# A change to a kernel

A Trainium2 kernel in raw Bass. Each change is traced through the code before it is run; then its result is given, and at the end why.

## The inputs

From the reference program:

~~~python
kernel_name = 'mk_macaron_d2_jaxref_r8_4ea749'
~~~

The reference program's inputs, by name, type and shape:

~~~text
L0_attn_x: float32 [8, 256, 128]
L0_attn_time_decay: float32 [128]
L0_attn_time_first: float32 [128]
L0_attn_W_tm: float32 [128, 384]
L0_attn_g1: float32 [128]
L0_attn_b1: float32 [128]
L0_attn_tmk: float32 [1, 1, 128]
L0_attn_tmv: float32 [1, 1, 128]
L0_attn_tmr: float32 [1, 1, 128]
L0_attn_W_cm: float32 [128, 512]
L0_attn_W_cp: float32 [512, 128]
L0_attn_g2: float32 [128]
L0_attn_b2: float32 [128]
L0_attn_cmk: float32 [1, 1, 128]
L0_attn_cmr: float32 [1, 1, 128]
L0_ffn_w_router: float32 [128, 8]
L0_ffn_fc1_w: float32 [8, 128, 256]
L0_ffn_fc2_w: float32 [8, 128, 128]
L0_ffn_gate_w: float32 [128, 256]
L0_ffn_up_w: float32 [128, 256]
L0_ffn_down_w: float32 [256, 128]
L1_attn_W_in: float32 [256, 128]
L1_attn_W_dt: float32 [16, 128]
L1_attn_b_dt: float32 [16]
L1_attn_W_B: float32 [1024, 128]
L1_attn_W_C: float32 [1024, 128]
L1_attn_W_out: float32 [128, 128]
L1_attn_A_log: float32 [16]
L1_ffn_w12: float32 [8, 256, 128]
L1_ffn_w3: float32 [8, 128, 128]
L1_ffn_shared_w1: float32 [512, 128]
L1_ffn_shared_w2: float32 [512, 128]
L1_ffn_shared_w3: float32 [128, 512]
L1_ffn_router_w: float32 [8, 128]
L1_ffn_expert_bias: float32 [8]
~~~

## The kernel

This version passes the check below. Parts that the changes do not touch are left out, as marked.

~~~python
from contextlib import ExitStack
import concourse.bass as bass
# ... lines 3 to 8 stand in the diff
U32 = mybir.dt.uint32
P = 128
BATCH, SEQ = 8, 256
TOKENS = BATCH * SEQ
TILES = TOKENS // P
BT = 4
BLK = BT * P
NBLK = TILES // BT
# ... lines 17 to 19 left out
class Count:
    def __init__(self, sem):
        self.sem = sem
        self.base = 0
    def at(self, value):
        least = value if isinstance(value, int) else value.min_val
        assert least + self.base > 0
        return value + self.base
class FfnWeights:
    def __init__(self, sb, tag, shared):
        self.shared = shared
        self.units = shared + EXPERTS
        self.up = [sb(f"{tag}_up{s}", [P, self.units, 2, P], F32R) for s in ("hi", "lo")]
        self.down = [sb(f"{tag}_down{s}", [P, self.units, P], F32R) for s in ("hi", "lo")]
        self.router = [sb(f"{tag}_router{s}", [P, EXPERTS], F32R) for s in ("hi", "lo")]
# ... lines 35 to 44 left out
        for (shape, parts, hi, lo), raw, (count, total) in zip(self.jobs, self.raws, self.arrived):
# ... lines 46 to 51 left out
def split_hi(nc, act, c, job):
    (shape, parts, hi, lo), raw, (count, total) = job
    act.wait_ge(count.sem, count.at(total))
    nc.scalar.copy(hi, raw).then_inc(c["raw_hi"].sem, 1)
def split_lo(nc, dve, c, job, k):
    (shape, parts, hi, lo), raw, arrived = job
    dve.wait_ge(c["raw_hi"].sem, c["raw_hi"].at(k + 1))
    nc.vector.tensor_tensor(lo, raw, hi.bitcast(F32), ALU.subtract).then_inc(c["raw_lo"].sem, 1)
def three_pass(pe, out, weights, moving, start, stop):
    pe.matmul(out, weights[0], moving[0], start=start, stop=False)
    pe.matmul(out, weights[0], moving[1], start=False, stop=False)
    return pe.matmul(out, weights[1], moving[0], start=False, stop=stop)
class Start:
    def __init__(self, nc, c, norm, x, xt, ident, half):
        self.nc, self.c, self.norm, self.x, self.xt, self.ident, self.half = (
            nc, c, norm, x, xt, ident, half)
# ... lines 68 to 76 left out
    def scale(self, pool):
        c, norm = self.c, self.norm
        pool.wait_ge(c["moments"].sem, c["moments"].at(NBLK + 1))
        self.nc.gpsimd.tensor_scalar(norm["veps"][:], norm["moments"][:, :, 1], LN_EPS, None, ALU.add).then_inc(c["veps"].sem, 1)
        pool.wait_ge(c["veps"].sem, c["veps"].at(NBLK + 1))
        self.nc.gpsimd.tensor_tensor(norm["rstd"][:], norm["veps"][:], self.half[:, 0:BT], ALU.pow).then_inc(c["rstd"].sem, 1)
# ... lines 83 to 95 left out
    def high(self, act, bank):
        c = self.c
        act.wait_ge(c["xt"].sem, c["xt"].at(NBLK + 1))
        self.nc.scalar.copy(self.xt[0][:, 0:BLK], bank).then_inc(c["xhi"].sem, 1)
    def low(self, dve, bank):
        c = self.c
        dve.wait_ge(c["xhi"].sem, c["xhi"].at(NBLK + 1))
        self.nc.vector.tensor_tensor(self.xt[1][:, 0:BLK], bank, self.xt[0][:, 0:BLK].bitcast(F32),
                                     ALU.subtract).then_inc(c["xlo"].sem, 1)
def ffn_phase(nc, tag, counts, spare, sb, ps, x, xt, consts, w, softmax, expert_bias, gate_dram, norm,
# ... lines 106 to 121 left out
    with ExitStack() as ctx:
# ... lines 123 to 157 left out
        def _(pe):
            def up(n, u):
# ... lines 160 to 164 left out
                three_pass(pe, ps_a[:, u % 2], [t[:, u, 0] for t in w.up], xs, True, True).then_inc(c["a"].sem, 1)
                pe.wait_ge(c["p1"].sem, c["p1"].at(g - 1))
                three_pass(pe, ps_b[:, u % 2], [t[:, u, 1] for t in w.up], xs, True, True).then_inc(c["b"].sem, 1)
# ... lines 168 to 174 left out
            def head(n, step):
# ... lines 176 to 181 left out
                if step == 1:
# ... lines 183 to 185 left out
                    three_pass(pe, ps_l[0:EXPERTS, :], [t[:] for t in w.router], xs, True, True).then_inc(c["lg"].sem, 1)
                if step == 2:
                    pe.wait_ge(c["lgs"].sem, c["lgs"].at(n + 1))
                    pe.sem_inc(spare["pe"], 1)
# ... lines 190 to 196 left out
                                 consts["ident"][:]).then_inc(c["gt"].sem, 1)
# ... lines 198 to 266 left out
                    act.wait_ge(c["gt"].sem, c["gt"].at(n + 1))
# ... lines 268 to 483 left out
        def _(sp):
            def rows(n):
# ... lines 486 to 517 left out
def rwkv_phase(nc, counts, spare, sb, ps, x, xt, consts, w, v):
# ... lines 519 to 525 left out
    with ExitStack() as ctx:
        def tiles(name, shape, dt=F32):
            return [ctx.enter_context(sb(f"rw_{name}{h}", shape, dt)) for h in range(2)]
# ... lines 529 to 547 left out
        ba, bv, bc = ([ctx.enter_context(ps(f"rw_{n}{h}", [P, BLK], F32)) for h in range(2)] for n in ("ba", "bv", "bc"))
# ... lines 549 to 551 left out
        ident = consts["ident"]
# ... lines 553 to 707 left out
        def _(dve):
# ... lines 709 to 729 left out
            def mix(name, h, i):
                m = i * 2 + h
                q, bank, xp, dst = {"k": (0, ba, xpk, key), "v": (1, bv, xpv, val), "r": (2, bc, xpr, rg)}[name]
# ... lines 733 to 777 left out
            def blend2(h, m):
                dve.wait_ge(c["r_q2"].sem, c["r_q2"].at(m + 1))
                V.scalar_tensor_tensor(out=t2[h][:], in0=t1[h][:], scalar=0.5, in1=val[h][:],
                                       op0=ALU.mult, op1=ALU.add).then_inc(c["r_y"].sem, 1)
            def receptance(h, m):
                dve.wait_ge(c["r_y"].sem, c["r_y"].at(m + 1))
                dve.wait_ge(c["r_tr"].sem, c["r_tr"].at(m + 1))
                V.scalar_tensor_tensor(out=t1[h][:], in0=rg[h][:], scalar=1.0, in1=t2[h][:],
                                       op0=ALU.add, op1=ALU.mult).then_inc(c["r_ry"].sem, 1)
            def add_x(h, m):
                dve.wait_ge(c["r_ry"].sem, c["r_ry"].at(m + 1))
                V.scalar_tensor_tensor(out=mid(x2[h]), in0=t1[h][:], scalar=0.5, in1=mid(y0[h]),
                                       op0=ALU.mult, op1=ALU.add).then_inc(c["r_x2"].sem, 1)
            def wrap_x(h, m):
                dve.wait_ge(c["r_x2"].sem, c["r_x2"].at(m + 1))
                V.tensor_copy(x2[h][:, :, 0:1], x2[h][:, :, SEQ:T1]).then_inc(c["r_x2w"].sem, 1)
            def ln2_stats(h, m):
# ... lines 795 to 799 left out
                dve.sem_inc(spare["dve"], 1)
# ... lines 801 to 809 left out
            def low2(h, m):
                dve.wait_ge(c["r_zh2"].sem, c["r_zh2"].at(m + 1))
                V.tensor_tensor(blk(xt[1], m), zf[h][:], blk(xt[0], m).bitcast(F32), ALU.subtract).then_inc(c["r_zl2"].sem, 1)
                dve.wait_ge(c["r_xp2"].sem, c["r_xp2"].at(m + 1))
                V.scalar_tensor_tensor(out=xpr[h][:], in0=zf[h][:], scalar=v["cmr"], in1=xpr[h][:],
                                       op0=ALU.mult, op1=ALU.add).then_inc(c["r_rr"].sem, 1)
            def channel(i):
                for j in range(4):
                    for h in range(2):
# ... lines 819 to 821 left out
                        V.scalar_tensor_tensor(out=xpv[h][:], in0=(ba[h], bv[h])[j % 2][:], scalar=v["cmk"], in1=xpk[h][:],
                                               op0=ALU.mult, op1=ALU.add).then_inc(c["r_kx"].sem, 1)
# ... lines 824 to 830 left out
                for h in range(2):
                    dve.wait_ge(c["r_sh"].sem, c["r_sh"].at(slot(i, 3, h)))
                    V.tensor_tensor(slo[h][:, 1], sqs[h][1], shi[h][:, 1].bitcast(F32), ALU.subtract).then_inc(c["r_sl"].sem, 1)
            def gated(h, m):
                dve.wait_ge(c["r_vv"].sem, c["r_vv"].at((m - h) * 4 + (7 + h)))
                dve.wait_ge(c["r_tr2"].sem, c["r_tr2"].at(m + 1))
                V.scalar_tensor_tensor(out=t1[h][:], in0=rg[h][:], scalar=1.0, in1=seqs(bc[h]),
                                       op0=ALU.add, op1=ALU.mult).then_inc(c["r_g"].sem, 1)
                dve.wait_ge(c["r_g"].sem, c["r_g"].at(m + 1))
                V.scalar_tensor_tensor(out=t4[h][:], in0=t1[h][:], scalar=0.5, in1=mid(x2[h]),
                                       op0=ALU.mult, op1=ALU.add).then_inc(c["r_o"].sem, 1)
            def add_out(h, m):
                dve.wait_ge(c["r_ot"].sem, c["r_ot"].at(m + 1))
                xb = x[:, bass.ts(m, BT)]
                V.tensor_tensor(xb, tok((b1, b2)[h]), xb, ALU.add).then_inc(c["r_out"].sem, 1)
# ... lines 846 to 906 left out
        def _(pool):
            G = nc.gpsimd
            half = consts["minus_half"]
            def ln_scale(n):
                some = slice(n * BT, n * BT + BT)
                r, var, half = rs1[:, :, some], mom1[:, some, 1], consts["minus_half"][:, some]
                if n == 0:
                    pool.wait_ge(c["r_mom"].sem, c["r_mom"].at(1))
                pool.sem_inc(spare["pool"], 1)
                G.tensor_scalar(r[:, 0], var, LN_EPS, None, ALU.add).then_inc(c["r_c1"].sem, 1)
                pool.wait_ge(c["r_c1"].sem, c["r_c1"].at(3 * n + 1))
                G.tensor_tensor(r[:, 1], r[:, 0], half, ALU.pow)
                G.tensor_scalar(r[:, 2], r[:, 0], LN_EPS, None, ALU.mult).then_inc(c["r_c1"].sem, 1)
                pool.wait_ge(c["r_c1"].sem, c["r_c1"].at(3 * n + 2))
                G.tensor_tensor(r[:, 3], r[:, 2], var, ALU.add).then_inc(c["r_c1"].sem, 1)
                pool.wait_ge(c["r_c1"].sem, c["r_c1"].at(3 * n + 3))
                G.tensor_tensor(r[:, 4], r[:, 3], half, ALU.pow).then_inc(c["r_rs"].sem, 1)
            def below_max(h, m):
                pool.wait_ge(c["r_M"].sem, c["r_M"].at(m + 1))
                G.tensor_tensor(t2[h][:], key[h][:], mid(mx[h]), ALU.subtract).then_inc(c["r_dk"].sem, 1)
            def below_peak(h, m):
                pool.wait_ge(c["r_pm"].sem, c["r_pm"].at(m + 1))
                G.tensor_tensor(t2[h][:], key[h][:], t4[h][:], ALU.subtract).then_inc(c["r_a2"].sem, 1)
            def bonus(h, m):
                pool.wait_ge(c["r_bb"].sem, c["r_bb"].at(m + 1))
                G.tensor_tensor(t3[h][:], prev(bb[h]), key[h][:], ALU.subtract).then_inc(c["r_du"].sem, 1)
            def ln2_scale(h, m):
                r = rs[h]
                pool.wait_ge(c["r_mom2"].sem, c["r_mom2"].at(m + 1))
                pool.sem_inc(spare["pool"], 1)
                G.tensor_scalar(r[:, 0], mom[h][:, :, 1], LN_EPS, None, ALU.add).then_inc(c["r_c2"].sem, 1)
                pool.wait_ge(c["r_c2"].sem, c["r_c2"].at(m + 1))
                G.tensor_tensor(r[:, 1], r[:, 0], half[:, 0:BT], ALU.pow).then_inc(c["r_rs2"].sem, 1)
            def square_lo(i):
                for j in range(3):
                    for h in range(2):
                        pool.wait_ge(c["r_sh"].sem, c["r_sh"].at(slot(i, j, h)))
                        G.tensor_tensor(slo[h][:, j % 2], sqs[h][j % 2], shi[h][:, j % 2].bitcast(F32),
                                        ALU.subtract).then_inc(c["r_sl"].sem, 1)
# ... lines 946 to 959 left out
    for name in RWKV_SEMS:
        if name in once:
            c[name].base += once[name]
        else:
            c[name].base += per.get(name, 1) * NBLK
RWKV_SEMS = ("r_st r_mom r_rs r_tok r_tt r_y0 r_zf r_zh r_zl r_xp r_kvr r_k r_v r_r r_M r_dm r_dk r_d r_B r_ln r_bb r_pm "
             "r_a1 r_a2 r_e r_ev r_aa r_du r_tr r_th r_q r_q2 r_y r_ry r_x2 r_x2w r_t2 r_st2 r_mom2 r_rs2 r_tok2 r_t3 "
# ... lines 967 to 982 stand in the diff
        def tiles(name, shape, dt=F32):
            return [one(f"{name}{h}", shape, dt) for h in range(2)]
        u, xraw, zs = keep["u"], keep["xraw"], keep["zs"]
        stats, mom = one("stats", [P, TILES, 6]), one("mom", [P, TILES, 2])
        rs = one("rs", [P, 2, TILES])
        na = one("na", [P, TILES, HEADS])
        dt, dA = u, na
        dAp = [one("dA" + p, [P, TILES, HEADS], F32R) for p in ("hi", "lo")]
# ... lines 991 to 1002 stand in the diff
        ps_y = ctx.enter_context(ps("mb_y", [P, 4, P], F32))
        ps_t = (ps_d[0], ps_d[1], ps_yt, ps_y)
        ps_in = [ps_c[k].rearrange("p (t f) s -> p t (f s)", t=2) for k in range(2)]
        xn = sm[0]
        ps_sum = ps_y[:, 0:2].rearrange("p t (m h) -> p t m h", h=HEADS)
# ... lines 1008 to 1013 stand in the diff
            return t.rearrange("p (r j d) -> p r j d", j=4, d=HEAD_DIM)
        def turned(t):
            return t.rearrange("p (j r d) -> p r j d", j=4, d=HEAD_DIM)
        def spread(t):
# ... lines 1018 to 1025 stand in the diff
        def _(pe):
            def piece(h, m, k, bank):
                for j in range(4):
                    last = three_pass(pe, bank[:, j], [t[:, PIECES[k], bass.ts(j, P)] for t in w["bc"]],
# ... lines 1030 to 1054 stand in the diff
                    pe.wait_ge(c["m_yc"].sem, c["m_yc"].at(m))
                pe.wait_ge(c["m_sm"].sem, c["m_sm"].at(m * 8 + (2 * q + 2)))
                pe.wait_ge(c["m_off"].sem, c["m_off"].at(m * 4 + (q + 1)))
                for part in range(3):
                    for k in range(4):
# ... lines 1060 to 1067 stand in the diff
                pe.wait_ge(c["m_yc"].sem, c["m_yc"].at(m + 1))
                pe.wait_ge(c["m_out"].sem, c["m_out"].at(m))
                pe.wait_ge(c["m_ee"].sem, c["m_ee"].at(1))
                for part in range(3):
                    last = pe.transpose(ps_y[:, part], yt[:, part], ident[:])
                last.then_inc(c["m_sel"].sem, 1)
            def turn_y(h, m):
                pe.wait_ge(c["m_yt"].sem, c["m_yt"].at(m + 1))
                for t in range(2):
                    last = pe.transpose(ps_y[:, t], ytok[:, t], ident[:])
                last.then_inc(c["m_yT"].sem, 1)
            def project_out(h, m):
                pe.wait_ge(c["m_yl"].sem, c["m_yl"].at(m + 1))
                for t in range(2):
                    last = three_pass(pe, ps_y[:, 2 + t], [q[:, bass.ts(t, P)] for q in yT], [q[:] for q in w["out"]],
                                      True, True)
                last.then_inc(c["m_ow"].sem, 1)
            def section(h, m, first=False, more=True):
                for q in range(GROUPS):
                    decay(h, m, q)
                    products(h, m, q, 0, more)
                    if q == 1 and not first:
                        to_tokens(1 - h, m - 1)
                    if q:
                        outputs(h, m, q - 1)
                    elif not first:
                        outputs(1 - h, m - 1, GROUPS - 1)
                    products(h, m, q, 1, more)
# ... lines 1096 to 1102 stand in the diff
            def turn(n):
                pe.wait_ge(c["m_tok"].sem, c["m_tok"].at(n + 1))
                for t in range(BT):
                    last = pe.transpose(ps_t[n][:, t], xn[n % 2][:, t], ident[:])
                last.then_inc(c["m_t"].sem, 1)
            def project(k):
                if k % 2 == 0:
                    pe.wait_ge(c["m_xl"].sem, c["m_xl"].at(k // 2 + 1))
                if k >= 2:
                    pe.wait_ge(c["m_zs"].sem, c["m_zs"].at(k - 1))
                for t in range(2):
                    last = three_pass(pe, ps_in[k % 2][:, t, 0:2 * P + HEADS], [q[:, bass.ts(2 * k + t, P)] for q in xt],
                                      [q[:] for q in w["in"]], True, True)
                last.then_inc(c["m_pj"].sem, 1)
            for name, k in credit.items():
                pe.sem_inc(c[name].sem, k)
# ... lines 1119 to 1127 left out
            for k in range(4, 8):
                project(k)
            pe.wait_ge(c["raw_lo"].sem, c["raw_lo"].at(5))
            for k in range(4):
# ... lines 1132 to 1138 stand in the diff
                for k in range(2):
# ... lines 1140 to 1145 stand in the diff
                section(0, i * 2 + 2)
            section(1, BATCH - 1, more=False)
            outputs(1, BATCH - 1, GROUPS - 1)
            to_tokens(1, BATCH - 1)
            turn_y(1, BATCH - 1)
            project_out(1, BATCH - 1)
        @block.scalar
        def _(act):
# ... lines 1154 to 1160 stand in the diff
            def take_y(h, m):
                act.wait_ge(c["m_yT"].sem, c["m_yT"].at(m + 1))
                nc.scalar.copy(yT[0][:], ps_turn).then_inc(c["m_yh"].sem, 1)
            def section(h, m, first=False, more=True):
                for q in range(GROUPS):
                    for t in range(2):
                        g = m * 8 + (2 * q + t)
                        act.wait_ge(c["m_D"].sem, c["m_D"].at(g + 1))
                        if q >= 2 or not first:
                            act.wait_ge(c["m_Y"].sem, c["m_Y"].at(m * 4 + (q - 1)))
                        A(sm[q % 2][t][:], ps_d[t][:], ACT.Exp).then_inc(c["m_E"].sem, 1)
                        if t == 0:
                            act.wait_ge(c["m_CB"].sem, c["m_CB"].at(g + 1))
                            nc.scalar.copy(off[q % 2][:], half(q, 0, more)[:, :, P:SEQ]).then_inc(c["m_off"].sem, 1)
                    if q == 0 and not first:
                        take_yt(1 - h, m - 1)
                    if q == 3 and not first:
                        take_y(1 - h, m - 1)
                    if more:
                        take_bc(1 - h, m + 1, q, half(q, 2))
            def take_x(n):
                act.wait_ge(c["m_t"].sem, c["m_t"].at(n + 1))
                nc.scalar.copy(xt[0][:, bass.ts(n, BLK)], ps_t[n][:].rearrange("p j c -> p (j c)")).then_inc(c["m_xh"].sem, 1)
            def take_in(k):
                act.wait_ge(c["m_pj"].sem, c["m_pj"].at(k + 1))
                tiles2 = slice(2 * k, 2 * k + 2)
                nc.scalar.copy(xraw[:, tiles2], ps_in[k % 2][:, :, 0:P])
                nc.scalar.copy(u[:, tiles2], ps_in[k % 2][:, :, 2 * P:2 * P + HEADS])
                A(zs[:, tiles2], ps_in[k % 2][:, :, P:2 * P], ACT.Silu).then_inc(c["m_zs"].sem, 1)
# ... lines 1190 to 1204 left out
            take_bc(0, 0, 0, ps_c[0])
            act.wait_ge(c["m_na"].sem, c["m_na"].at(1))
            A(na[:], na[:], ACT.Exp).then_inc(c["m_ex"].sem, 1)
            take_bc(0, 0, 1, ps_c[1])
            act.wait_ge(c["m_ex"].sem, c["m_ex"].at(2))
# ... lines 1210 to 1217 stand in the diff
                section(0, i * 2 + 2)
            section(1, BATCH - 1, more=False)
            take_yt(1, BATCH - 1)
            take_y(1, BATCH - 1)
# ... lines 1222 to 1247 stand in the diff
                V.tensor_tensor(by_head(ytok[:, 0]), turned(ps_y[:, 0]), by_head(zs[:, m * 2]), ALU.mult)
                dve.wait_ge(c["m_yo"].sem, c["m_yo"].at(m + 1))
                V.tensor_tensor(by_head(yo[:]), turned(ps_y[:, 1]), by_head(yo[:]), ALU.add).then_inc(c["m_yb"].sem, 1)
                dve.wait_ge(c["m_yb"].sem, c["m_yb"].at(m + 1))
                V.tensor_tensor(ytok[:, 1], yo[:], zs[:, m * 2 + 1], ALU.mult).then_inc(c["m_yt"].sem, 1)
            def low_y(h, m):
                dve.wait_ge(c["m_yh"].sem, c["m_yh"].at(m + 1))
                V.tensor_tensor(yT[1][:], ps_turn, yT[0][:].bitcast(F32), ALU.subtract).then_inc(c["m_yl"].sem, 1)
            def add_out(h, m):
                dve.wait_ge(c["m_ow"].sem, c["m_ow"].at(m + 1))
                xb = x[:, bass.ts(m, 2)]
                V.tensor_tensor(xb, ps_y[:, 2:4], xb, ALU.add).then_inc(c["m_out"].sem, 1)
# ... lines 1260 to 1276 stand in the diff
                for j in range(n * BT, n * BT + BT):
                    last = V.bn_stats(stats[:, j], x[:, j])
                last.then_inc(c["m_st"].sem, 1)
                dve.wait_ge(c["m_st"].sem, c["m_st"].at(n + 1))
                for j in range(n * BT, n * BT + BT):
                    last = V.bn_aggr(mom[:, j], stats[:, j])
                last.then_inc(c["m_mom"].sem, 1)
            def normed(n):
                dve.wait_ge(c["m_rs"].sem, c["m_rs"].at(n + 1))
                if n >= 2:
                    dve.wait_ge(c["m_t"].sem, c["m_t"].at(n - 1))
                for j in range(BT):
                    t = n * BT + j
                    last = V.tensor_scalar(xn[n % 2][:, j], x[:, t], mom[:, t, 0:1], rs[:, 1, t:t + 1], ALU.subtract, ALU.mult)
                last.then_inc(c["m_tok"].sem, 1)
            def low_x(n):
                dve.wait_ge(c["m_xh"].sem, c["m_xh"].at(n + 1))
# ... lines 1294 to 1299 stand in the diff
            norm(1)
            normed(0)
            split_lo(nc, dve, c, jobs[3], 3)
            normed(1)
# ... lines 1304 to 1307 left out
            normed(2)
            norm(3)
            low_x(2)
            normed(3)
            dve.wait_ge(c["filled"].sem, c["filled"].at(2))
            V.tensor_copy(consts["gt"][:], consts["gt_f"][:])
            V.tensor_copy(consts["le"][:], consts["le_f"][:])
            low_x(3)
            dve.wait_ge(c["m_ex"].sem, c["m_ex"].at(1))
            V.tensor_scalar(v["neg_a"][:], v["neg_a"][:], -1.0, None, ALU.mult)
            dve.wait_ge(c["m_zs"].sem, c["m_zs"].at(8))
# ... lines 1319 to 1326 stand in the diff
            V.tensor_tensor(dA[:], dt[:], v["neg_a"][:].unsqueeze(1).broadcast_to([P, TILES, HEADS]), ALU.mult).then_inc(c["m_dA"].sem, 1)
            dve.wait_ge(c["m_dA"].sem, c["m_dA"].at(1))
# ... lines 1329 to 1337 stand in the diff
                section(0, i * 2 + 2)
            section(1, BATCH - 1, more=False)
            gated(1, BATCH - 1)
            low_y(1, BATCH - 1)
            add_out(1, BATCH - 1)
        @block.gpsimd
        def _(pool):
            G = nc.gpsimd
            def inputs(h, m, used):
                if used:
                    pool.wait_ge(c["m_Y"].sem, c["m_Y"].at(m * 4 - 4))
                for t in range(2):
                    xin = xraw[:, m * 2 + t].rearrange("p (h d) -> p h d", d=HEAD_DIM)
                    for r in range(GROUPS):
                        s = slice(4 * r, 4 * r + 4)
                        last = G.tensor_tensor(columns(xp[h][:, t], r), xin[:, s],
                                               dt[:, m * 2 + t, s].unsqueeze(2).broadcast_to([P, 4, HEAD_DIM]), ALU.mult)
                last.then_inc(c["m_xp"].sem, 1)
                pool.wait_ge(c["m_xp"].sem, c["m_xp"].at(m + 1))
                for r in range(GROUPS):
# ... lines 1358 to 1372 stand in the diff
                                pattern=[[0, 4], [1, P]], channel_multiplier=-1).then_inc(c["m_sm"].sem, 1)
# ... lines 1374 to 1384 stand in the diff
                some = slice(n * BT, n * BT + BT)
                pool.wait_ge(c["m_mom"].sem, c["m_mom"].at(n + 1))
                G.tensor_scalar(rs[:, 0, some], mom[:, some, 1], LN_EPS, None, ALU.add).then_inc(c["m_c"].sem, 1)
                pool.wait_ge(c["m_c"].sem, c["m_c"].at(n + 1))
                G.tensor_tensor(rs[:, 1, some], rs[:, 0, some], consts["minus_half"][:, some], ALU.pow).then_inc(c["m_rs"].sem, 1)
            G.memset(consts["gt_f"][:], 1.0)
            G.memset(consts["le_f"][:], 1.0).then_inc(c["filled"].sem, 1)
# ... lines 1392 to 1394 left out
            G.affine_select(out=consts["gt_f"][:], in_=consts["gt_f"][:], compare_op=ALU.is_gt, fill=0.0, base=0,
                            pattern=[[-1, P]], channel_multiplier=1)
            G.affine_select(out=consts["le_f"][:], in_=consts["le_f"][:], compare_op=ALU.is_ge, fill=0.0, base=0,
                            pattern=[[1, P]], channel_multiplier=-1).then_inc(c["filled"].sem, 1)
            scale(2)
            scale(3)
            for h in range(2):
                G.memset(xp[h][:], 0.0)
# ... lines 1403 to 1423 stand in the diff
def program(nc, a, out):
    with ExitStack() as ctx:
        def sb(name, shape, dt):
            return ctx.enter_context(nc.sbuf_tensor(name, shape, dt))
        def sem(name):
            return ctx.enter_context(nc.semaphore(name))
        x = sb("x", [P, TILES, P], F32)
        xt = [sb(f"xt_{s}", [P, TOKENS], F32R) for s in ("hi", "lo")]
        consts = {
            "ident": sb("ident", [P, P], F32),
            "iota8": sb("iota8", [P, BT, EXPERTS], F32),
            "minus_half": sb("minus_half", [P, TILES], F32),
        }
        bias = sb("bias", [P, EXPERTS], F32)
        norm = {"stats": sb("norm_stats", [P, BT, 6], F32), "moments": sb("norm_moments", [P, BT, 2], F32),
                "veps": sb("norm_veps", [P, BT], F32), "rstd": sb("norm_rstd", [P, BT], F32),
                "xn": sb("norm_xn", [P, BT, P], F32)}
        names = ("a b sil p1 hhi hlo prod row0 row1 row2 row3 store stored down route xn xt xhi xlo lg lgs lgt gth gates gt gts acc_s ot out "
# ... lines 1442 to 1448 stand in the diff
        x_dram = a["L0_attn_x"].rearrange("b (h p) c -> p (b h) c", p=P)
        out_dram = out.rearrange("b (h p) c -> p (b h) c", p=P)
        def ffn_jobs(w, gate, up, down, e_up, e_down, router):
# ... lines 1452 to 1454 left out
            for h in range(2):
                s = slice(S + 4 * h, S + 4 * h + 4)
# ... lines 1457 to 1465 left out
        def owned(scope):
            return lambda name, shape, dt: scope.enter_context(nc.sbuf_tensor(name, shape, dt))
# ... lines 1468 to 1477 left out
        kept = {"xraw": sb("mb_xraw", [P, TILES, P], F32)}
# ... lines 1479 to 1509 left out
        def setup():
            with ExitStack() as scope:
                w0_set = RawWeights(owned(scope), counts, "w0", w0_jobs(), one_semaphore=False)
                block = scope.enter_context(nc.Block())
                @block.gpsimd
                def _(pool):
                    nc.gpsimd.memset(consts["ident"][:], 0.0).then_inc(counts["filled"].sem, 1)
# ... lines 1517 to 1519 left out
                    pool.wait_ge(counts["filled"].sem, counts["filled"].at(1))
                    nc.gpsimd.affine_select(out=consts["ident"][:], in_=consts["ident"][:],
                                            compare_op=ALU.not_equal, fill=1.0, base=0, pattern=[[-1, P]],
                                            channel_multiplier=1)
                @block.sync
                def _(sp):
                    sp.dma_start(x[:], x_dram).then_inc(counts["io"].sem, 16)
                    w0_set.load(sp)
                    sp.dma_start(bias[:], a["L1_ffn_expert_bias"].rearrange("(a e) -> a e", a=1).broadcast_to(
                        [P, EXPERTS])).then_inc(counts["io"].sem, 16)
# ... lines 1530 to 1532 left out
                    sp.wait_ge(counts["io"].sem, counts["io"].at(32))
# ... lines 1534 to 1560 left out
        def mamba_stage():
            with ExitStack() as scope:
# ... lines 1563 to 1567 left out
                mv = dict(mb_vec, neg_a=keep("mb_nega", [P, HEADS], F32))
# ... lines 1569 to 1601 left out
        if STAGES[-1][:3] != "ffn":
            with nc.Block() as block:
                @block.sync
                def _(sp):
                    sp.dma_start(out_dram, x[:]).then_inc(counts["io"].sem, 16)
                    sp.wait_ge(counts["io"].sem, counts["io"].at(16))
# ... lines 1608 to 1633 left out
~~~

## The check

Each version is built for the chip and then run in the instruction-level simulator with its race detector on. The run must end, and the outputs must be finite and agree with the reference within bounds. A version can fail by a data race, a semaphore race, a deadlock, NaN or inf, wrong values, a read of memory that it has not written, or a refusal by the build. The simulator fills memory that was never written with NaN and refuses most reads of bytes that still belong to an earlier tile. The race detector takes semaphore waits and drains, with what follows from them, as order. Queue order serves between TensorE's matmuls and transposes, except in the row-tile case below; on another engine it does not order a compute instruction's write after an earlier compute instruction's read, whatever the distance. It also counts as data races, when nothing orders them, two engines on one PSUM bank and 32-partition quadrant, reads included; two matmuls from different row tiles of one tiling mode into one bank and quadrant; and two Pool instructions in which different Q7 cores both read or both write the same 16 partitions, the cores being counted from each operand's start partition. A wait on an engine's compute instruction covers its earlier compute instructions. Most reads of SBUF or PSUM bytes last written under another tensor's name are refused, padding included.

## Change 1, to the kernel above

~~~diff
--- before.py
+++ after.py
@@ -3,6 +3,7 @@
 from concourse import mybir
 ALU = mybir.AluOpType
 ACT = mybir.ActivationFunctionType
+AX = mybir.AxisListType
 F32 = mybir.dt.float32
 F32R = mybir.dt.float32r
 BF16 = mybir.dt.bfloat16
@@ -967,16 +968,17 @@
              "r_zf2 r_zh2 r_zl2 r_xp2 r_rr r_tr2 r_kk r_kx r_sq r_sh r_sl r_vv r_g r_o r_ot r_out r_c1 r_c2 r_pad").split()
 HEADS, STATE, HEAD_DIM = 16, 64, 8
 MAMBA_SEMS = ("m_st m_mom m_c m_rs m_tok m_t m_xh m_xl m_pj m_u m_na m_ex m_ln m_dt m_dA m_dh m_dl m_zs m_sum m_ee "
-              "m_bc m_bh m_rh m_rl m_D m_E m_CB m_off m_read m_sm m_xp m_xd m_Y m_yc m_sel m_yo m_yb m_yt m_yT m_yh m_yl m_ow "
+              "m_bc m_bh m_mask m_grid m_cut m_rest m_wide m_C m_H m_T m_mv m_D m_E m_CB m_off m_read m_sm m_xp m_xd m_Y m_yc m_sel m_yo m_yb m_yt m_yT m_yh m_yl m_ow "
               "m_out").split()
+SPENT = RWKV_SEMS[:len(MAMBA_SEMS)]
 def mamba_phase(nc, counts, spare, sb, ps, x, xt, consts, w, v, keep, mb):
     c = counts
     credit = {"m_out": 1, "m_E": 2, "m_yc": 1}
+    GRID, FLOOR = 24576.0, -128.0
     for name, k in credit.items():
         c[name].base += k
     GROUPS = HEADS // 4
     PIECES = (0, 2, 1, 3)
-    USES = 3 * GROUPS
     with ExitStack() as ctx:
         def one(name, shape, dt=F32):
             return ctx.enter_context(sb(f"mb_{name}", shape, dt))
@@ -991,12 +993,22 @@
         ee = one("ee", [P, 2, BATCH, HEADS])
         xp, xd = tiles("xp", [P, 2, HEADS, 32]), tiles("xd", [P, HEADS, 32])
         yo, ytok = one("yo", [P, P]), one("ytok", [P, 2, P])
-        bc = [tiles("bc" + p, [P, 4, 4, SEQ], F32R) for p in ("hi", "lo")]
+        bc = tiles("bc", [P, 4, 4, SEQ])
         yt = one("yt", [P, 3, P])
         yT = [one("yT" + p, [P, SEQ], F32R) for p in ("hi", "lo")]
-        rh, rl = tiles("rh", [P, 4, P], F32R), tiles("rl", [P, 4, P], F32R)
+        mv = [tiles(f"mv{t}", [P, 4, P], F32R) for t in range(2)]
+        rows = tiles("rows", [P, 2, P], F32R)
+        odd, even, minus_odd, minus_low = (one(n, [P, 1]) for n in ("odd", "even", "minus_odd", "minus_low"))
+        own = one("own", [P, 4])
+        grid = one("grid", [P, TILES * HEADS])
+        cut = one("cut", [P, 2, TILES * HEADS])
+        cut_p = [one("cut" + p, [P, 2, TILES * HEADS], F32R) for p in ("hi", "lo")]
+        wide = [one("wide" + p, [P, TILES, P], F32R) for p in ("hi", "lo")]
+        off = tiles("off", [P, 4, P])
+        first = [t[:].rearrange("p k l -> p (k l)").bitcast(F32R) for t in off]
+        parts = tiles("parts", [P, BLK], F32R)
+        ends, starts = wide
         sm = [tiles(f"sm{q}", [P, 4, P]) for q in range(2)]
-        off = tiles("off", [P, 4, P])
         ps_d = [ctx.enter_context(ps(f"mb_d{t}", [P, 4, P], F32)) for t in range(2)]
         ps_c = [ctx.enter_context(ps(f"mb_c{t}", [P, 4, SEQ], F32)) for t in range(2)]
         ps_yt = ctx.enter_context(ps("mb_pyt", [P, 4, P], F32))
@@ -1008,6 +1020,8 @@
         ps_turn = ps_y[:, 0:2].rearrange("p t c -> p (t c)")
         block = ctx.enter_context(nc.Block())
         ident = consts["ident"]
+        def m_positive(m):
+            return not isinstance(m, int) or m > 0
         def head_of(q, k):
             return 4 * q + 2 * (k % 2) + k // 2
         def by_head(t):
@@ -1018,8 +1032,10 @@
             return t.rearrange("p (r j) -> p r j", j=4).unsqueeze(3).broadcast_to([P, GROUPS, 4, HEAD_DIM])
         def columns(t, r):
             return t[:, 4 * r:4 * r + 4, HEAD_DIM * r:HEAD_DIM * r + HEAD_DIM]
-        def use(m, q, j, more=True):
-            return m * USES + (4 + (3 if more else 2) * q + j)
+        def spread_rows(t, kind):
+            return t[:].rearrange("p t (q r k) -> p (t q) r k", q=GROUPS, r=8)[:, :, 4 * kind:4 * kind + 4]
+        def compact(t, kind):
+            return t[:, kind].rearrange("p (g k) -> p g k", k=4).unsqueeze(2).broadcast_to([P, TILES * GROUPS, 4, 4])
         def half(q, j, more=True):
             return ps_c[((3 if more else 2) * q + j) % 2]
         @block.tensor
@@ -1030,25 +1046,40 @@
                                       [q[:, bass.ts(m, SEQ)] for q in xt], True, True)
                 last.then_inc(c["m_bc"].sem, 1)
             def decay(h, m, q):
+                if q == 0:
+                    pe.wait_ge(c["m_mv"].sem, c["m_mv"].at(m + 1))
+                band = slice(32 * q, 32 * q + 32)
                 for t in range(2):
-                    g = m * 8 + (2 * q + t)
-                    pe.wait_ge(c["m_rl"].sem, c["m_rl"].at(g + 1))
-                    pe.wait_ge(c["m_rh"].sem, c["m_rh"].at(g + 1))
-                    pe.wait_ge(c["m_E"].sem, c["m_E"].at(g - 1))
-                    out = ps_d[t][:].rearrange("p h l -> p (h l)")
-                    pe.matmul(out, consts["gt"][:], rh[t][:].rearrange("p h l -> p (h l)"), start=True, stop=False)
-                    pe.matmul(out, consts["gt"][:], rl[t][:].rearrange("p h l -> p (h l)"), start=False,
-                              stop=True).then_inc(c["m_D"].sem, 1)
+                    pe.wait_ge(c["m_E"].sem, c["m_E"].at(m * 8 + (2 * q + t - 1)))
+                    pe.matmul(ps_d[t][:].rearrange("p h l -> p (h l)"), rows[h][band, t],
+                              mv[t][h][band].rearrange("p h l -> p (h l)"), start=True, stop=True).then_inc(c["m_D"].sem, 1)
+            def bank_free(m, q, j, more):
+                if j == 0 and q == 0:
+                    pe.wait_ge(c["m_bh"].sem, c["m_bh"].at(m * 4 + 4))
+                    if m_positive(m):
+                        pe.wait_ge(c["m_read"].sem, c["m_read"].at(m * 8))
+                elif j == 0:
+                    pe.wait_ge(c["m_read"].sem, c["m_read"].at(m * 8 + (2 * q if more else 2 * q - 1)))
+                elif j == 1 and (more or q == 0):
+                    pe.wait_ge(c["m_bh"].sem, c["m_bh"].at(m * 4 + (4 + q)))
+                elif j == 1:
+                    pe.wait_ge(c["m_read"].sem, c["m_read"].at(m * 8 + 2 * q))
+                else:
+                    pe.wait_ge(c["m_read"].sem, c["m_read"].at(m * 8 + (2 * q + 1)))
             def products(h, m, q, t, more):
-                pe.wait_ge(c["m_read"].sem, c["m_read"].at(use(m, q, t, more) - 1))
+                bank_free(m, q, t, more)
                 for k in (0, 2, 1, 3):
                     hd = head_of(q, k)
-                    rows = slice(STATE * (hd % 2), STATE * (hd % 2) + STATE)
+                    state = slice(STATE * (hd % 2), STATE * (hd % 2) + STATE)
                     r, j = hd // 2 // 4, hd // 2 % 4
-                    B = [p[h][rows, r, j, bass.ts(t, P)] for p in bc]
-                    C = [p[h][rows, 2 + r, j, t * P:SEQ] for p in bc]
-                    last = three_pass(pe, half(q, t, more)[:, k, 0:SEQ - t * P], B, C, True, True)
+                    last = pe.matmul(half(q, t, more)[:, k, 0:SEQ - t * P], bc[h][state, r, j, bass.ts(t, P)],
+                                     bc[h][state, 2 + r, j, t * P:SEQ], start=True, stop=True)
                 last.then_inc(c["m_CB"].sem, 1)
+            def cumulate(g, bank):
+                for t in range(BT):
+                    for k in range(2):
+                        last = pe.matmul(bank[:, t], wide[k][:, g * BT + t], consts["le"][:], start=k == 0, stop=k == 1)
+                last.then_inc(c["m_C"].sem, 1)
             def outputs(h, m, q):
                 if q == 0:
                     pe.wait_ge(c["m_xd"].sem, c["m_xd"].at(m + 1))
@@ -1060,8 +1091,8 @@
                         hd = head_of(q, k)
                         lhs = xd[h][:, hd] if part == 2 else xp[h][:, part, hd]
                         rhs = off[q % 2][:, k] if part == 2 else sm[q % 2][part][:, k]
-                        rows = slice(32 * (hd % 4), 32 * (hd % 4) + 32)
-                        last = pe.matmul(ps_yt[rows, part], lhs, rhs, start=q == 0 and part == 0,
+                        quarter = slice(32 * (hd % 4), 32 * (hd % 4) + 32)
+                        last = pe.matmul(ps_yt[quarter, part], lhs, rhs, start=q == 0 and part == 0,
                                          stop=q == GROUPS - 1 and part == 2)
                 last.then_inc(c["m_Y"].sem, 1)
             def to_tokens(h, m):
@@ -1096,7 +1127,7 @@
                     if q == 3 and not first:
                         turn_y(1 - h, m - 1)
                     if more:
-                        pe.wait_ge(c["m_read"].sem, c["m_read"].at(use(m, q, 2) - 1))
+                        bank_free(m, q, 2, more)
                         piece(1 - h, m + 1, q, half(q, 2))
                 if not first:
                     project_out(1 - h, m - 1)
@@ -1132,7 +1163,7 @@
                 if k < 2:
                     pe.wait_ge(c["m_zs"].sem, c["m_zs"].at(7 + k))
                 else:
-                    pe.wait_ge(c["m_read"].sem, c["m_read"].at(k - 1))
+                    pe.wait_ge(c["m_bh"].sem, c["m_bh"].at(k - 1))
                 piece(0, 0, k, ps_c[k % 2])
             pe.wait_ge(c["m_dl"].sem, c["m_dl"].at(1))
             for t, tri in ((0, "gt"), (1, "le")):
@@ -1140,6 +1171,12 @@
                     part = dAp[k][:].rearrange("p (m t) h -> p t m h", t=2)[:, t]
                     last = pe.matmul(ps_sum[:, t], consts[tri][:], part, start=k == 0, stop=k == 1)
             last.then_inc(c["m_sum"].sem, 1)
+            pe.wait_ge(c["m_wide"].sem, c["m_wide"].at(4))
+            for g, bank in enumerate((ps_d[0], ps_d[1], ps_yt)):
+                cumulate(g, bank)
+            pe.wait_ge(c["m_T"].sem, c["m_T"].at(1))
+            cumulate(3, ps_d[0])
+            pe.wait_ge(c["m_T"].sem, c["m_T"].at(4))
             section(0, 0, first=True)
             with pe.Fori(0, BATCH // 2 - 1) as i:
                 section(1, i * 2 + 1)
@@ -1154,7 +1191,7 @@
             A = nc.scalar.activation
             def take_bc(h, m, k, bank):
                 act.wait_ge(c["m_bc"].sem, c["m_bc"].at(m * 4 + (k + 1)))
-                nc.scalar.copy(bc[0][h][:, PIECES[k]], bank[:]).then_inc(c["m_bh"].sem, 1)
+                nc.scalar.copy(bc[h][:, PIECES[k]], bank[:]).then_inc(c["m_bh"].sem, 1)
             def take_yt(h, m):
                 act.wait_ge(c["m_Y"].sem, c["m_Y"].at(m * 4 + 4))
                 nc.scalar.copy(yt[:], ps_yt[:, 0:3]).then_inc(c["m_yc"].sem, 1)
@@ -1210,8 +1247,16 @@
             A(na[:], na[:], ACT.Ln, bias=1.0).then_inc(c["m_ln"].sem, 1)
             take_bc(0, 0, 2, ps_c[0])
             take_bc(0, 0, 3, ps_c[1])
+            act.wait_ge(c["m_cut"].sem, c["m_cut"].at(1))
+            for kind in range(2):
+                nc.scalar.copy(spread_rows(wide[0], kind), compact(cut_p[0], kind)).then_inc(c["m_wide"].sem, 1)
             act.wait_ge(c["m_sum"].sem, c["m_sum"].at(1))
             A(ee[:], ps_sum, ACT.Exp).then_inc(c["m_ee"].sem, 1)
+            for g, bank in enumerate((ps_d[0], ps_d[1], ps_yt, ps_d[0])):
+                act.wait_ge(c["m_C"].sem, c["m_C"].at(g + 1))
+                if g >= 2:
+                    act.wait_ge(c["m_T"].sem, c["m_T"].at(g - 1))
+                nc.scalar.copy(first[g % 2], bank[:].rearrange("p t l -> p (t l)")).then_inc(c["m_H"].sem, 1)
             section(0, 0, first=True)
             with act.Fori(0, BATCH // 2 - 1) as i:
                 section(1, i * 2 + 1)
@@ -1222,26 +1267,49 @@
         @block.vector
         def _(dve):
             V = nc.vector
-            def low_bc(h, m, k, bank):
-                dve.wait_ge(c["m_bh"].sem, c["m_bh"].at(m * 4 + (k + 1)))
-                V.tensor_tensor(bc[1][h][:, PIECES[k]], bank[:], bc[0][h][:, PIECES[k]].bitcast(F32),
-                                ALU.subtract).then_inc(c["m_read"].sem, 1)
-            def right(m, q, t, first=False):
-                g = m * 8 + (2 * q + t)
-                if not first:
-                    dve.wait_ge(c["m_D"].sem, c["m_D"].at(g - 1))
-                for k in range(4):
-                    hd = head_of(q, k)
-                    last = V.tensor_scalar(rh[t][:, k], consts["le_f"][:], dAp[0][:, m * 2 + t, hd:hd + 1].bitcast(F32),
-                                           None, ALU.mult)
-                last.then_inc(c["m_rh"].sem, 1)
+            def row_masks():
+                kept = ident[:].rearrange("p (g o k) -> p o g k", o=2, k=4)
+                V.tensor_reduce(odd[:], kept[:, 1], AX.XY, ALU.add)
+                V.tensor_reduce(even[:], kept[:, 0], AX.XY, ALU.add)
+                V.tensor_reduce(minus_odd[:], kept[:, 1], AX.XY, ALU.add, negate=True)
+                V.tensor_reduce(minus_low[:], ident[:].rearrange("p (u v k) -> p v u k", v=2, k=8)[:, 1], AX.XY, ALU.add,
+                                negate=True)
+                V.tensor_reduce(own[:], ident[:].rearrange("p (g k) -> p k g", k=4), AX.X, ALU.add).then_inc(c["m_mask"].sem, 1)
+            def split_sums():
+                flat = dA[:].rearrange("p t h -> p (t h)")
+                dve.wait_ge(c["m_dA"].sem, c["m_dA"].at(1))
+                V.tensor_scalar(grid[:], flat, FLOOR, GRID, ALU.max, ALU.add).then_inc(c["m_grid"].sem, 1)
+                dve.wait_ge(c["m_grid"].sem, c["m_grid"].at(1))
+                V.tensor_scalar(cut[:, 0], grid[:], -GRID, None, ALU.add).then_inc(c["m_grid"].sem, 1)
+                dve.wait_ge(c["m_grid"].sem, c["m_grid"].at(2))
+                V.scalar_tensor_tensor(out=cut[:, 1], in0=flat, scalar=FLOOR, in1=cut[:, 0], op0=ALU.max,
+                                       op1=ALU.subtract).then_inc(c["m_grid"].sem, 1)
+                dve.wait_ge(c["m_grid"].sem, c["m_grid"].at(3))
+                V.tensor_copy(cut_p[0][:], cut[:]).then_inc(c["m_cut"].sem, 1)
+                dve.wait_ge(c["m_cut"].sem, c["m_cut"].at(1))
+                V.tensor_tensor(cut_p[1][:], cut[:], cut_p[0][:].bitcast(F32), ALU.subtract).then_inc(c["m_rest"].sem, 1)
+                dve.wait_ge(c["m_rest"].sem, c["m_rest"].at(1))
+                for kind in range(2):
+                    V.tensor_copy(spread_rows(wide[1], kind), compact(cut_p[1], kind)).then_inc(c["m_wide"].sem, 1)
+            def row_parts(g, bank):
+                dve.wait_ge(c["m_H"].sem, c["m_H"].at(g + 1))
+                dve.wait_ge(c["m_mask"].sem, c["m_mask"].at(1))
+                V.scalar_tensor_tensor(out=parts[g % 2][:], in0=first[g % 2].bitcast(F32), scalar=minus_low[:],
+                                       in1=bank[:].rearrange("p t l -> p (t l)"), op0=ALU.mult,
+                                       op1=ALU.add).then_inc(c["m_T"].sem, 1)
+                dve.wait_ge(c["m_T"].sem, c["m_T"].at(g + 1))
+                some = slice(g * BT, g * BT + BT)
+                of = parts[g % 2][:].bitcast(F32).rearrange("p (t l) -> p t l", t=BT)
+                V.tensor_scalar(ends[:, some], of, even[:], odd[:], ALU.mult, ALU.add)
+                V.tensor_scalar(starts[:, some], of, minus_odd[:], even[:], ALU.mult, ALU.add).then_inc(c["m_grid"].sem, 1)
             def decayed(m, q, t, more):
                 g = m * 8 + (2 * q + t)
                 dve.wait_ge(c["m_E"].sem, c["m_E"].at(g + 1))
                 dve.wait_ge(c["m_CB"].sem, c["m_CB"].at(g + 1))
                 if t == 0:
                     dve.wait_ge(c["m_off"].sem, c["m_off"].at(m * 4 + (q + 1)))
-                V.tensor_tensor(sm[q % 2][t][:], sm[q % 2][t][:], half(q, t, more)[:, :, 0:P], ALU.mult).then_inc(c["m_read"].sem, 1)
+                V.scalar_tensor_tensor(out=sm[q % 2][t][:], in0=sm[q % 2][t][:], scalar=1.0, in1=half(q, t, more)[:, :, 0:P],
+                                       op0=ALU.min, op1=ALU.mult).then_inc(c["m_read"].sem, 1)
             def gated(h, m):
                 dve.wait_ge(c["m_sel"].sem, c["m_sel"].at(m + 1))
                 V.tensor_tensor(by_head(yo[:]), turned(ps_y[:, 2]), spread(ee[:, 1, m]), ALU.mult).then_inc(c["m_yo"].sem, 1)
@@ -1260,17 +1328,11 @@
             def section(h, m, first=False, more=True):
                 for q in range(GROUPS):
                     for t in range(2):
-                        if q + 1 < GROUPS:
-                            right(m, q + 1, t)
-                        elif more:
-                            right(m + 1, 0, t)
                         decayed(m, q, t, more)
                     if q == 2 and not first:
                         gated(1 - h, m - 1)
                     if q == 3 and not first:
                         low_y(1 - h, m - 1)
-                    if more:
-                        low_bc(1 - h, m + 1, q, half(q, 2))
                 if not first:
                     add_out(1 - h, m - 1)
             def norm(n):
@@ -1294,6 +1356,7 @@
                 V.tensor_tensor(xt[1][:, bass.ts(n, BLK)], ps_t[n][:].rearrange("p j c -> p (j c)"),
                                 xt[0][:, bass.ts(n, BLK)].bitcast(F32), ALU.subtract).then_inc(c["m_xl"].sem, 1)
             jobs = split_jobs([mb])
+            row_masks()
             norm(0)
             for k in range(3):
                 split_lo(nc, dve, c, jobs[k], k)
@@ -1319,8 +1382,6 @@
             V.tensor_tensor(u[:], u[:], v["b_dt"][:].unsqueeze(1).broadcast_to([P, TILES, HEADS]), ALU.add).then_inc(c["m_u"].sem, 1)
             dve.wait_ge(c["m_u"].sem, c["m_u"].at(1))
             V.scalar_tensor_tensor(out=na[:], in0=u[:], scalar=-1.0, in1=u[:], op0=ALU.mult, op1=ALU.min).then_inc(c["m_na"].sem, 1)
-            for k in range(2):
-                low_bc(0, 0, k, ps_c[k])
             dve.wait_ge(c["m_ln"].sem, c["m_ln"].at(1))
             V.scalar_tensor_tensor(out=dt[:], in0=u[:], scalar=0.0, in1=na[:], op0=ALU.max, op1=ALU.add).then_inc(c["m_dt"].sem, 1)
             dve.wait_ge(c["m_dt"].sem, c["m_dt"].at(1))
@@ -1329,9 +1390,9 @@
             V.tensor_copy(dAp[0][:], dA[:]).then_inc(c["m_dh"].sem, 1)
             dve.wait_ge(c["m_dh"].sem, c["m_dh"].at(1))
             V.tensor_tensor(dAp[1][:], dA[:], dAp[0][:].bitcast(F32), ALU.subtract).then_inc(c["m_dl"].sem, 1)
-            for t in range(2):
-                right(0, 0, t, first=True)
-                low_bc(0, 0, 2 + t, ps_c[t])
+            split_sums()
+            for g, bank in enumerate((ps_d[0], ps_d[1], ps_yt, ps_d[0])):
+                row_parts(g, bank)
             section(0, 0, first=True)
             with dve.Fori(0, BATCH // 2 - 1) as i:
                 section(1, i * 2 + 1)
@@ -1358,15 +1419,17 @@
                     last = G.tensor_tensor(columns(xd[h], r), columns(xp[h][:, 0], r),
                                            ee[:, 0, m, 4 * r:4 * r + 4].unsqueeze(2).broadcast_to([P, 4, HEAD_DIM]), ALU.mult)
                 last.then_inc(c["m_xd"].sem, 1)
-            def right(m, q, t, first=False):
-                if not first:
-                    pool.wait_ge(c["m_D"].sem, c["m_D"].at(m * 8 + (2 * q + t - 1)))
-                part = dAp[1][:, m * 2 + t, 4 * q:4 * q + 4].bitcast(F32).rearrange("p (b a) -> p a b", a=2)
-                G.tensor_tensor(rl[t][:].rearrange("p (a b) l -> p a b l", a=2),
-                                consts["le_f"][:].unsqueeze(1).unsqueeze(1).broadcast_to([P, 2, 2, P]),
-                                part.unsqueeze(3).broadcast_to([P, 2, 2, P]), ALU.mult).then_inc(c["m_rl"].sem, 1)
+            def ranges(h, m):
+                if m_positive(m) and not (isinstance(m, int) and m < 2):
+                    pool.wait_ge(c["m_D"].sem, c["m_D"].at(m * 8 - 8))
+                col = own[:].rearrange("p (b a) -> p a b", a=2).unsqueeze(3).broadcast_to([P, 2, 2, P])
+                for t in range(2):
+                    G.tensor_tensor(mv[t][h][:].rearrange("p (a b) l -> p a b l", a=2),
+                                    ends[:, m * 2 + t].bitcast(F32).unsqueeze(1).unsqueeze(1).broadcast_to([P, 2, 2, P]),
+                                    col, ALU.mult)
+                G.tensor_copy(rows[h][:], starts[:, bass.ds(m * 2, 2)]).then_inc(c["m_mv"].sem, 1)
             def causal(m, q, t, more):
-                pool.wait_ge(c["m_read"].sem, c["m_read"].at(use(m, q, t, more) + 1))
+                pool.wait_ge(c["m_read"].sem, c["m_read"].at(m * 8 + (2 * q + t + 1)))
                 pool.sem_inc(spare["pool"], 1)
                 tile = sm[q % 2][t]
                 G.affine_select(out=tile[:], in_=tile[:], compare_op=ALU.is_ge, fill=0.0, base=0,
@@ -1374,11 +1437,9 @@
             def section(h, m, first=False, more=True):
                 for q in range(GROUPS):
                     for t in range(2):
-                        if q + 1 < GROUPS:
-                            right(m, q + 1, t)
-                        elif more:
-                            right(m + 1, 0, t)
                         causal(m, q, t, more)
+                    if q == 1 and more:
+                        ranges(1 - h, m + 1)
                     if q == 2 and more:
                         inputs(1 - h, m + 1, not first)
             def scale(n):
@@ -1403,21 +1464,22 @@
                 last = G.memset(xd[h][:], 0.0)
             last.then_inc(c["filled"].sem, 1)
             pool.wait_ge(c["filled"].sem, c["filled"].at(3))
-            pool.wait_ge(c["m_dl"].sem, c["m_dl"].at(1))
-            for t in range(2):
-                right(0, 0, t, first=True)
+            pool.wait_ge(c["m_grid"].sem, c["m_grid"].at(4))
+            ranges(0, 0)
             pool.wait_ge(c["m_ee"].sem, c["m_ee"].at(1))
             inputs(0, 0, False)
+            pool.wait_ge(c["m_grid"].sem, c["m_grid"].at(7))
             section(0, 0, first=True)
             with pool.Fori(0, BATCH // 2 - 1) as i:
                 section(1, i * 2 + 1)
                 section(0, i * 2 + 2)
             section(1, BATCH - 1, more=False)
-    for name, k in {"m_st": 4, "m_mom": 4, "m_c": 4, "m_rs": 4, "m_tok": 4, "m_t": 4, "m_xh": 4, "m_xl": 4, "m_pj": 8, "m_zs": 8,
+    for name, k in {"m_mask": 1, "m_grid": 7, "m_cut": 1, "m_rest": 1, "m_wide": 4, "m_C": 4, "m_H": 4, "m_T": 4,
+                    "m_st": 4, "m_mom": 4, "m_c": 4, "m_rs": 4, "m_tok": 4, "m_t": 4, "m_xh": 4, "m_xl": 4, "m_pj": 8, "m_zs": 8,
                     "m_u": 1, "m_na": 1, "m_ex": 2, "m_ln": 1, "m_dt": 1, "m_dA": 1, "m_dh": 1, "m_dl": 1, "m_sum": 1, "m_ee": 1,
                     "filled": 3, "raw_hi": 5, "raw_lo": 5}.items():
         c[name].base += k
-    for name, k in {"m_bc": 4, "m_bh": 4, "m_rh": 8, "m_rl": 8, "m_D": 8, "m_E": 8, "m_CB": 8, "m_off": 4, "m_read": USES, "m_sm": 8,
+    for name, k in {"m_bc": 4, "m_bh": 4, "m_mv": 1, "m_D": 8, "m_E": 8, "m_CB": 8, "m_off": 4, "m_read": 8, "m_sm": 8,
                     "m_xp": 1, "m_xd": 1, "m_Y": 4, "m_yc": 1, "m_sel": 1, "m_yo": 1, "m_yb": 1, "m_yt": 1, "m_yT": 1,
                     "m_yh": 1, "m_yl": 1, "m_ow": 1, "m_out": 1}.items():
         c[name].base += k * BATCH
@@ -1442,7 +1504,7 @@
                  "stats moments veps rstd score gap filled io raw0 raw1 raw2 raw3 raw4 raw5 raw_hi raw_lo rw_raw w1_raw mb_raw").split()
         counts = {n: Count(sem("s_" + n)) for n in names}
         counts.update({n: Count(sem(n)) for n in RWKV_SEMS})
-        counts.update({n: Count(sem(n)) for n in MAMBA_SEMS})
+        counts.update({n: counts[spent] if spent else Count(sem(n)) for n, spent in zip(MAMBA_SEMS, SPENT)})
         spare = {n: sem("spare_" + n) for n in ("pe", "act", "dve", "pool")}
         w1 = FfnWeights(sb, "w1", 4)
         gate_dram = nc.dram_tensor("gate_rows", (NBLK * EXPERTS * BT, P), F32, kind="Internal").ap()
~~~

### Trace

1. Hunks in order.
   - `AX` added.
   - Semaphore names `m_mask` to `m_mv` replace `m_rh m_rl`; `SPENT` is a prefix of `RWKV_SEMS`; `GRID`/`FLOOR` added, `USES` removed.
   - Buffers: `bc` becomes one F32 pair; `rh`/`rl` go; `mv`, `rows`, masks, `grid`, `cut`, `cut_p`, `wide` (alias `ends`, `starts`), `parts` come; `first` aliases `off`.
   - TensorE: `decay` with K=32 bands, `bank_free`, single-pass `products`, `cumulate` on `ps_d`/`ps_yt`.
   - ScalarE: `take_bc` to F32, two `wide[0]` copies, four `first` copies.
   - VectorE: `row_masks`, `split_sums`, `row_parts`, `decayed` with a min; `low_bc` and `right` removed.
   - Pool: `ranges` replaces `right`; `causal` counts change.
   - Totals: `m_read` 8 per m, `m_mv` 1; `counts` maps m names onto r names.

2. Semaphore sharing. MAMBA_SEMS counts 20 + 29 + 1 = 50; RWKV_SEMS 22 + 20 + 19 = 61. The zip therefore covers every name, one-to-one, and the last pair is `m_out`/`r_kx`. Both names hold one `Count`, so `base` carries over. Does the rwkv accounting match its real increments? It rests on `once` and `per`, which are left out. The printed code adds them to every name, so nothing shows an error. Credits still come through `pe.sem_inc`: for `m_E`, `at(-1)` is the value one below the credited base, which is met.

3. Totals. `m_grid`: three in `split_sums` plus four in `row_parts` = 7. `m_wide`: two from ScalarE, two from VectorE, awaited only at 4. `m_C`, `m_H`, `m_T`: 4 each. `m_bh`: 4 × 8. `m_read`: only `decayed`, 8 × 8. `m_mv`: one for each of m = 0..7. All match the added bases.

4. Setup chain. ScalarE `spread_rows(wide[0], kind)` waits `m_cut`; VectorE fills `wide[1]` after `m_rest`. Kinds 0 and 1 cover r = 0..7 in every 32-column group, so all 128 columns are written. The PE waits `m_wide` 4, which follows `low_x` and the ScalarE reads of `ps_t`, so `ps_d` and `ps_yt` are free. Three cumulates go to three banks; the fourth into `ps_d[0]` waits `m_T` 1, which follows `m_H` 1 and the VectorE read. Sections wait `m_T` 4.

5. `row_parts` overwrites `ends[:, some]`, which is `wide`. Could the PE still read it? `m_H` g+1 follows `m_C` g+1, so no. `parts[0]` is rewritten at g=2 after g=0's tensor_scalars read it, and queue order does not serve there. At g=1 VectorE waits `m_T` 2, an instruction after those reads, and that wait covers them. `first[0]` is rewritten by ScalarE at g=2 after `m_T` 1. The later `off` copy follows `m_D`, hence `m_T` 4.

6. Meaning. `cumulate` gives inclusive sums over l. Rows r even put the sum in `ends` and 1 in `starts`; r odd put 1 in `ends` and minus the sum in `starts`. `minus_low` is -1 for r = 2, 3, 6, 7, so those hold the remainder after the F32R rounding. `own` selects column p mod 4, and "(b a) -> a b" gives k = 2a+b the offset 2b+a, equal to `head_of`. The band product is cum(l) - cum(s), the old strict sum for l ≥ s. GRID makes steps of 2^-9; sums within 128 × 128 need 23 bits, so two pieces hold them, and the second kind holds the residue.

7. For l < s the exponent is now positive: `A(sm..., ps_d..., ACT.Exp)` may overflow to +inf. Then `op0=ALU.min` with 1.0 gives 1, times finite CB, and `affine_select` fills 0. No inf minus inf or 0 times inf arises. Whether an intermediate inf itself counts depends on the size of dA, which is left out. This stays open as a risk.

8. `decay` tiling. Bands at rows 0, 32, 64, 96 all write bank `ps_d[t]` in every quadrant. Are different row tiles ordered? Matmul g waits `m_E` for g-1 exps, covering exp g-2 on that bank, which waited `m_D` of matmul g-2. At g=2: one exp. At g=63: 62. Ordered. In `products`, k 0 and 1 (row 0) share one bank of `ps_c`, k 2 and 3 (row 64) the other, so row tiles never share a bank.

9. `bank_free` with more: uses alternate 0,1,0,1..., and each bank's previous use lies two back. j=0, q: previous is q-1's t=1, count 8m+2q, as coded. j=1: previous is piece q-1 of m+1, `m_bh` 4m+4+q. j=2: previous is q's t=0, 8m+2q+1; that `decayed` waited `m_off`, so the ScalarE read is done too. q=0, j=0 takes all four `m_bh` plus 8m reads. For m=7 without more the bank is j: 2q-1 and 2q are right for q ≥ 1. Prologue pieces 2 and 3 wait `m_bh` 1 and 2.

10. `bc` reuse. `take_bc` writes the other half after `m_bc`, a PE instruction later than the products of m-1. Products use F32 on both operands, 256 columns at most. Row tiles of 64 are legal.

11. `ranges`. m=1 in `section(0,0)` waits nothing and writes fresh `mv[t][1]`. m=2 waits `m_D` 8, m=7 waits 48, both covering section m-2's reads. The copy of `rows` carries `m_mv` and comes last on Pool, so the wait covers the two multiplies. Initial `m_grid` 4 covers tiles 0..3; 7 comes before later ranges. All operands start at partition 0, so no two Q7 cores cross.

12. Deadlock walk. VectorE `m_dl` releases `m_sum`; ScalarE does `wide[0]` first, needing only `m_cut`; then `m_ee`, then the `m_H` loop. Pool waits `m_grid` 4, `m_ee`, then 7; the PE waits `m_mv` 1. No cycle. In a section, PE q=2 waits exps of q=1, which need `m_Y` of q=-1; piece q waits the first read of q. These only reach back.

13. Masks. `ident` is written by Pool in `setup`, an earlier block, and reduced along free dims only, so VectorE can do it, as the Trainium skill says of free-dimension streams. `row_parts` waits `m_mask` before using them as per-partition scalars. `decayed` and `row_parts` each take one PSUM input. Space: removed 32 + 8 KiB, added about 37 KiB; no growth.

14. Forecast. No fault is found. The riskiest new access is the reuse of `wide` as `ends`/`starts`, closed by `dve.wait_ge(c["m_H"].sem, c["m_H"].at(g + 1))`. The remaining doubts are a transient inf in `sm` and the unseen rwkv counts. A pass is expected.

Verdict before the run: it passes the check (chance of passing: 72 in 100).

### Result

The version produced NaN or inf.

~~~text
NonfiniteError: dt.float32@mb_d0_set:[[512, 128], [1, 512]]_acted has 29270 nonfinite elements, 44.6624755859375%
~~~

## Trying a fix

Step 7 left this open. The message's `mb_d0` is `ps_d[0]`, `_acted` its `ACT.Exp`; 29270 of 65536 entries, 44.66 percent, fit the half with l < s. The min in `decayed` comes too late: the exponent must be capped at zero before `Exp`.

~~~diff
--- before.py
+++ after.py
@@ -1206,5 +1206,7 @@
                         if q >= 2 or not first:
                             act.wait_ge(c["m_Y"].sem, c["m_Y"].at(m * 4 + (q - 1)))
-                        A(sm[q % 2][t][:], ps_d[t][:], ACT.Exp).then_inc(c["m_E"].sem, 1)
+                        A(sm[q % 2][t][:], ps_d[t][:], ACT.Relu, scale=-1.0).then_inc(c["m_H"].sem, 1)
+                        act.wait_ge(c["m_H"].sem, c["m_H"].at(g + 5))
+                        A(sm[q % 2][t][:], sm[q % 2][t][:], ACT.Exp, scale=-1.0).then_inc(c["m_E"].sem, 1)
                         if t == 0:
                             act.wait_ge(c["m_CB"].sem, c["m_CB"].at(g + 1))
@@ -1480,5 +1482,5 @@
                     "filled": 3, "raw_hi": 5, "raw_lo": 5}.items():
         c[name].base += k
-    for name, k in {"m_bc": 4, "m_bh": 4, "m_mv": 1, "m_D": 8, "m_E": 8, "m_CB": 8, "m_off": 4, "m_read": 8, "m_sm": 8,
+    for name, k in {"m_bc": 4, "m_bh": 4, "m_mv": 1, "m_H": 8, "m_D": 8, "m_E": 8, "m_CB": 8, "m_off": 4, "m_read": 8, "m_sm": 8,
                     "m_xp": 1, "m_xd": 1, "m_Y": 4, "m_yc": 1, "m_sel": 1, "m_yo": 1, "m_yb": 1, "m_yt": 1, "m_yT": 1,
                     "m_yh": 1, "m_yl": 1, "m_ow": 1, "m_out": 1}.items():
~~~

With x the exponent, `Relu` gives max(-x, 0), and `Exp` of its negative never exceeds 1. The `m_H` wait orders the pair: 4 setup increments plus g + 1 make g + 5, and 8 per m join the total. `m_E` still frees `ps_d`, since `Exp` follows `Relu`; the `m_Y` wait still guards `sm`. No buffer is added. A rounding or accounting fault hidden behind the overflow remains the main doubt. Chance of passing: 77 in 100.

The patched version passed the check.

The run confirms that, with each exponent capped before `Exp`, the check passes with the added `m_H` counts; the patched version was not run on a chip. The patch cures the overflow. It gives up the single ScalarE pass per tile: `Relu`, a wait on `m_H`, then `Exp`. The min in `decayed` is now left over and could be tidied away, while `affine_select` must still zero the entries with l < s.

## Why change 1 failed

A nonfinite result of the `Exp` is refused at the instruction that writes it, so a min or a select behind it comes too late. Fp32 exp overflows just above 88, and `FLOOR` = -128.0 allows up to 127 × 128 = 16256 for l < s.

Before the change, `gt` against `le_f` summed only steps with s < j ≤ l, so those elements held 0.

On a chip, by the code's arithmetic, min(inf, 1) is 1 and the fill is 0, so likely only the checker objects (not run).

The trace in hindsight. Step 7 was at the cause: "the exponent is now positive". It then let the later min and fill excuse it, and left open "Whether an intermediate inf itself counts depends on the size of dA, which is left out". That mixes two questions. Whether inf counts is the check's rule, which fails a version for "NaN or inf" without limiting it to outputs. Size was hinted in print: `FLOOR` = -128.0 admits a single step whose exp overflows, and up to 127 steps add up. Step 6 had already written "cum(l) - cum(s)" and compared it with the old sum only "for l ≥ s"; the other half is where the protection was lost. Step 14 then ranked the reuse of `wide` as the riskiest access and called the inf a remaining doubt. The semaphore counts (50 of 61), the 40 KiB removed and the 37 KiB added recount correctly. No second fault showed when the patched version ran.

To carry over. When a masked sum becomes a difference of prefix sums, work out the values in the masked half before the Exp, since a min or a select afterwards does not stop this check from refusing the inf that the Exp writes.
